# A change to a kernel

A Trainium2 kernel in Tile for eight cores. Each change is traced through the code before it is run; then its result is given, and at the end why.

## The inputs

From the reference program:

~~~python
kernel_name = 'mk_cond_seq_d1_seqx_r2_3b6518'
_drawn_inputs = setup_float32
def setup_float32(seed: int=0):
    np.random.seed(seed)
    _w = jnp.asarray
    def _rec_inputs():
        import jax
        import jax.numpy as jnp
        _rk = jax.random.key(0)
        x = -0.000125 + 0.9999 * jax.random.normal(jax.random.fold_in(_rk, 1), (4, 1024, 1024), jnp.float32)
        _lenS = 1024 - jax.random.randint(jax.random.fold_in(_rk, 7), (4,), 0, max(1, 1024 // 4) + 1, jnp.int32)
        _lenS2 = 1024 - jax.random.randint(jax.random.fold_in(_rk, 8), (4,), 0, max(1, 1024 // 4) + 1, jnp.int32)
        cond_2048 = 0.00782532 + 1.00527 * jax.random.normal(jax.random.fold_in(_rk, 11), (4, 1024), jnp.float32)
        return (x, cond_2048)
    x, cond_2048 = _rec_inputs()
    def _L0_cond_setup():
        import jax, jax.numpy as jnp
        import numpy as np
        B, T, LATENT, FFN, TEMB = (4, 2048, 128, 512, 1024)
        D = 8 * LATENT
        LN_EPS = 1e-05
        def _layernorm(h, g, b):
            mu = jnp.mean(h, axis=-1, keepdims=True)
            var = jnp.mean(jnp.square(h - mu), axis=-1, keepdims=True)
            return (h - mu) * jax.lax.rsqrt(var + LN_EPS) * g + b
        key = jax.random.key(0)
        ks = jax.random.split(key, 12)
        s1 = 1.0 / np.sqrt(LATENT)
        s2 = 1.0 / np.sqrt(FFN)
        sd = 1.0 / np.sqrt(D)
        st = 1.0 / np.sqrt(TEMB)
        return {'x': jax.random.normal(ks[0], (B, T, D), dtype=jnp.float32), 'emb': jax.random.normal(ks[1], (B, TEMB), dtype=jnp.float32), 'W1': jax.random.uniform(ks[2], (8, LATENT, FFN), jnp.float32, -s1, s1), 'b1': jax.random.uniform(ks[3], (8, FFN), jnp.float32, -s1, s1), 'W2': jax.random.uniform(ks[4], (8, FFN, LATENT), jnp.float32, -s2, s2), 'b2': jax.random.uniform(ks[5], (8, LATENT), jnp.float32, -s2, s2), 'emb_W': jax.random.uniform(ks[6], (TEMB, 2 * D), jnp.float32, -st, st), 'emb_b': jax.random.uniform(ks[7], (2 * D,), jnp.float32, -st, st), 'ln_g': jnp.ones((D,), jnp.float32), 'ln_b': jnp.zeros((D,), jnp.float32), 'out_W': jax.random.uniform(ks[8], (D, D), jnp.float32, -sd, sd), 'out_b': jax.random.uniform(ks[9], (D,), jnp.float32, -sd, sd)}
    _L0_cond_all = _L0_cond_setup()
    _L0_cond_in = {k: v for k, v in _L0_cond_all.items() if k in ('W1', 'b1', 'W2', 'b2', 'emb_W', 'emb_b', 'ln_g', 'ln_b', 'out_W', 'out_b')}
    del _L0_cond_all
    return {'x': x, 'cond_2048': cond_2048, 'L0_cond_W1': _L0_cond_in['W1'], 'L0_cond_b1': _L0_cond_in['b1'], 'L0_cond_W2': _L0_cond_in['W2'], 'L0_cond_b2': _L0_cond_in['b2'], 'L0_cond_emb_W': _L0_cond_in['emb_W'], 'L0_cond_emb_b': _L0_cond_in['emb_b'], 'L0_cond_ln_g': _L0_cond_in['ln_g'], 'L0_cond_ln_b': _L0_cond_in['ln_b'], 'L0_cond_out_W': _L0_cond_in['out_W'], 'L0_cond_out_b': _L0_cond_in['out_b']}
def setup_float32(seed=0):
    import zlib
    import numpy as np
    out = dict(_drawn_inputs(seed))
    spreads = {'L0_cond_ln_g': (1.0, 0.2), 'L0_cond_ln_b': (0.0, 0.1)}
    factors = {'L0_cond_emb_b': 6.371, 'L0_cond_out_b': 3.407}
    for name, (base, spread) in spreads.items():
        noise = np.random.default_rng([zlib.crc32(name.encode()), seed]).standard_normal(out[name].shape)
        drawn = base * np.exp(spread * noise) if base else spread * noise
        out[name] = jnp.asarray(drawn.astype(out[name].dtype))
    for name, factor in factors.items():
        out[name] = (out[name] * factor).astype(out[name].dtype)
    return out
def setup_inputs():
    return {k: jnp.asarray(v).astype(jnp.bfloat16) for k, v in setup_float32(0).items()}
~~~

## The kernel

This version passes the check below.

~~~python
import numpy as np
from concourse import bass, masks, mybir
from concourse.libnrt import (
    PhysicalAddress,
    get_dma_mask_from_physical,
    logical_to_physical_core_id,
)
BF = mybir.dt.bfloat16
F32 = mybir.dt.float32
ACT = mybir.ActivationFunctionType
ALU = mybir.AluOpType
ET = mybir.EngineType
ALL = ("core_a", "core_b", "hbm")
GROUPS = [[0], [1, 2], [3]]
MODE = {(0, 1): "D", (0, 3): "D", (0, 5): "P", (0, 7): "P"}
LAT = 0.2
PRIO = {}
PIECES = {t: [(0, 512), (512, 512)] for t in range(3)}
PIECES[0] = [(0, 256), (256, 256), (512, 512)]
PIECES[3] = [(0, 512), (512, 256), (768, 256)]
NPIECE = sum(len(p) for p in PIECES.values())
def input_shard_spec():
    return {
        "x": (("core_a", "core_b"), "hbm", None),
        "L0_cond_emb_W": (None, ALL),
        "L0_cond_emb_b": (ALL,),
    }
class Plan:
    def __init__(self, slots):
        self.tasks = {}
        self.slots = slots
    def add(self, name, eng, dur, deps, prio, fn, take=None, free=None, at=0.0):
        self.tasks[name] = dict(
            name=name, eng=eng, dur=dur, deps=deps, prio=PRIO.get(name, prio), fn=fn, take=take,
            free=free, at=at,
        )
    def order(self):
        end, free_at, out = {}, {}, []
        released = {k: [0.0] * n for k, n in self.slots.items()}
        waits = {n: len(set(t["deps"])) for n, t in self.tasks.items()}
        users = {}
        for n, t in self.tasks.items():
            for d in set(t["deps"]):
                users.setdefault(d, []).append(n)
        ready = {}
        def arm(n):
            t = self.tasks[n]
            r = t["at"]
            for d in t["deps"]:
                e = self.tasks[d]["eng"]
                r = max(r, end[d] + (LAT if e != t["eng"] else 0.13 if e == "DVE" else 0.0))
            ready[n] = r + {"LINK": 0.9, "ODMA": 1.6}.get(t["eng"], 0.0)
        for n, w in waits.items():
            if not w:
                arm(n)
        while ready:
            best = None
            for n, r in ready.items():
                t = self.tasks[n]
                if t["take"]:
                    if not released[t["take"]]:
                        continue
                    r = max(r, released[t["take"]][0])
                s = max(r, free_at.get(t["eng"], 0.0))
                key = (round(s, 1), t["prio"], n)
                if best is None or key < best[0]:
                    best = (key, s, n)
            if best is None:
                break
            _, s, n = best
            t = self.tasks[n]
            del ready[n]
            if t["take"]:
                released[t["take"]].pop(0)
            end[n] = s + t["dur"]
            free_at[t["eng"]] = end[n]
            if t["free"]:
                released[t["free"]].append(end[n] + LAT)
                released[t["free"]].sort()
            out.append(n)
            for u in users.get(n, ()):
                waits[u] -= 1
                if not waits[u]:
                    arm(u)
        return out, end
def kernel(tc, ins, outs):
    nc = tc.nc
    x = ins["x"]
    out = outs[0][:, :, :].rearrange("b t d -> (b t) d").rearrange("(r t p) d -> p r t d", r=8, p=128)
    W1, W2 = ins["L0_cond_W1"], ins["L0_cond_W2"]
    oWv = ins["L0_cond_out_W"][:, :].rearrange("(k p) n -> p k n", p=128)
    EPS = 1e-5
    with (
        tc.sbuf_pool(name="const", bufs=1) as cp,
        tc.sbuf_pool(name="work", bufs=2) as wp,
        tc.psum_pool(name="ps", bufs=2) as ps,
    ):
        xt = [cp.tile([128, 1024], BF, name=f"xt{t}") for t in range(4)]
        xTg = [cp.tile([128, 8, 128 * len(G)], BF, name=f"xTg{g}") for g, G in enumerate(GROUPS)]
        w1 = [cp.tile([128, 2, 512], BF, name=f"w1_{i}") for i in range(4)]
        w2 = [cp.tile([128, 2, 4, 128], BF, name=f"w2_{i}") for i in range(4)]
        ow = [cp.tile([128, 8, 512], BF, name=f"ow{h}") for h in range(2)]
        ew = cp.tile([128, 8, 256], BF, name="ew")
        b2pad = cp.tile([128, 1024], BF, name="b2pad")
        ones128 = cp.tile([128, 128], BF, name="ones128")
        embb = cp.tile([1, 256], BF, name="embb")
        cnd = cp.tile([32, 128], BF, name="cnd")
        gb4 = cp.tile([4, 2, 256], BF, name="gb4")
        warm = cp.tile([128, 512], BF, name="warm")
        selH = cp.tile([8, 8, 128], BF, name="selH")
        rows = cp.tile([4, 2, 256], BF, name="rows")
        b1row = cp.tile([1, 4096], BF, name="b1row")
        b1n = cp.tile([8, 512], BF, name="b1n")
        ident = cp.tile([128, 128], BF, name="ident")
        ones = cp.tile([1, 256], BF, name="ones")
        mhalf = cp.tile([128, 1], F32, name="mhalf")
        b2bc = cp.tile([128, 1024], BF, name="b2bc")
        obbc = cp.tile([128, 1024], BF, name="obbc")
        b1T = cp.tile([128, 4, 8], F32, name="b1T")
        cT = cp.tile([128, 4, 8], F32, name="cT")
        ct = cp.tile([128, 4, 8], F32, name="ct")
        semb = cp.tile([128, 8, 4, 2], BF, name="semb")
        esrc = cp.tile([8, 256], BF, name="esrc")
        edst = cp.tile([8, 256], BF, name="edst")
        Abc = cp.tile([128, 1024], BF, name="Abc")
        Cbc = cp.tile([128, 1024], BF, name="Cbc")
        ysb = [cp.tile([128, 1024], BF, name=f"ysb{t}") for t in range(4)]
        st = [cp.tile([128, 2, 6], F32, name=f"st{t}") for t in range(4)]
        mv = [cp.tile([128, 2], F32, name=f"mv{t}") for t in range(4)]
        rs = [cp.tile([128, 1], F32, name=f"rs{t}") for t in range(4)]
        sT = [cp.tile([128, 8, 128], BF, name=f"sT{t}") for t in range(4)]
        osb = [[cp.tile([128, n], BF, name=f"osb{t}_{c}") for c, n in PIECES[t]] for t in range(4)]
        big = [[cp.tile([128, 8, n], BF, name=f"big{t}_{c}") for c, n in PIECES[t]] for t in range(4)]
        with (
            tc.manual_schedule(engines={ET.PE, ET.Activation, ET.DVE, ET.Pool, ET.SP}),
            tc.collective(
                replica_groups=[list(range(8))], shared_outs=[b[:] for row in big for b in row] + [edst[:]],
                sems=NPIECE + 1,
            ) as cc,
        ):
            def ld_w(i):
                nc.sync.dma_start(out=w1[i][:], in_=W1[2 * i : 2 * i + 2].rearrange("e l f -> l e f"))
                nc.sync.dma_start(
                    out=w2[i][:], in_=W2[2 * i : 2 * i + 2].rearrange("e (p c) l -> p e c l", c=4)
                )
            def ld_x(t):
                nc.sync.dma_start(out=xt[t][:], in_=x[0, t * 128 : t * 128 + 128, :])
            ld_x(0)
            nc.vector.memset(b2pad[:], 0.0)
            nc.scalar.dma_start(
                out=cnd[:], in_=ins["cond_2048"][:, :].rearrange("b (c p) -> (b c) p", p=128)
            )
            nc.scalar.dma_start(out=b1n[:], in_=ins["L0_cond_b1"][:, :])
            nc.scalar.dma_start(out=b2pad[0:1, :], in_=ins["L0_cond_b2"][:, :].flatten().unsqueeze(0))
            nc.scalar.dma_start(out=b1row[:], in_=ins["L0_cond_b1"][:, :].flatten().unsqueeze(0))
            nc.scalar.preload_act_table(ACT.Gelu)
            nc.vector.memset(warm[:], 0.0)
            nc.vector.memset(ones[:], 1.0)
            nc.vector.memset(ones128[:], 1.0)
            nc.vector.memset(mhalf[:], -0.5)
            masks.make_identity(nc, ident[:])
            ld_w(0)
            nc.gpsimd.dma_start(
                out=gb4[:, 0, :], in_=ins["L0_cond_ln_g"][:].rearrange("(r c) -> r c", c=256)
            )
            nc.gpsimd.dma_start(
                out=gb4[:, 1, :], in_=ins["L0_cond_ln_b"][:].rearrange("(r c) -> r c", c=256)
            )
            nc.gpsimd.dma_start(out=embb[:], in_=ins["L0_cond_emb_b"][:].unsqueeze(0))
            ld_w(1)
            ld_w(2)
            nc.sync.dma_start(
                out=ew[:], in_=ins["L0_cond_emb_W"][:, :].rearrange("(c p) n -> p c n", p=128)
            )
            ld_w(3)
            ld_x(1)
            ld_x(2)
            P = Plan({"h": 3, "y": 2, "o": 2, "t": 1, "hT": 6})
            add = P.add
            xat = [3.1, 11.8, 12.6, 14.8]
            AT_EDST = 14.3
            AT_OB = 15.4
            wat = [4.6, 6.2, 7.8, 11.0]
            tl = {}
            def b2b(h):
                def pe():
                    p = tl["b2", h] = ps.tile([128, 512], F32, name="o", tag="o")
                    nc.tensor.matmul(
                        p[:], lhsT=ones128[:], rhs=b2pad[:, h * 512 : h * 512 + 512], start=True, stop=True
                    )
                def ev():
                    nc.scalar.copy(b2bc[:, h * 512 : h * 512 + 512], tl["b2", h][:])
                add(f"b2p{h}", "PE", 0.43, ["warm1"], -19 + h / 10, pe, take="o", at=4.9)
                add(f"b2e{h}", "ACT", 0.48, [f"b2p{h}"], 0, ev, free="o")
            def cnd_pe():
                p = tl["cnd"] = ps.tile([128, 64], BF, name="o", tag="o")
                nc.tensor.transpose(p[:, 0:32], cnd[:], ident[0:32, 0:32])
                for c in range(4):
                    nc.tensor.transpose(p[:, 32 + 8 * c : 40 + 8 * c], b1n[:, c::4], ident[0:8, 0:8])
            def cnd_ev():
                p = tl["cnd"]
                nc.vector.tensor_copy(b1T[:], p[:, 32:64].rearrange("p (c e) -> p c e", c=4))
                nc.vector.tensor_scalar(
                    cT[:], p[:, 0:32].rearrange("p (b c) -> p b c", b=4), 0.5, None, ALU.mult
                )
            def sel_ev():
                nc.vector.tensor_scalar(
                    selH[:], ident[0:8, 0:8].unsqueeze(2).broadcast_to([8, 8, 128]), 0.5, None, ALU.mult
                )
            def semb_ev():
                for d in range(2):
                    nc.vector.scalar_tensor_tensor(
                        semb[:, :, :, d].rearrange("p c b -> p b c"), ct[:], 1.0, cT[:], ALU.add, ALU.mult
                    )
            def warm_pe(n):
                def f():
                    p = ps.tile([128, 512], F32, name="y", tag="y", bufs=2)
                    for _ in range(n):
                        nc.tensor.matmul(p[:], lhsT=warm[:, 0:128], rhs=warm[:], start=True, stop=True)
                return f
            add("warm0", "PE", 2.56, [], -20, warm_pe(6), take="y", free="y", at=0.6)
            add("warm1", "PE", 0.43, ["xp01"], -20, warm_pe(1), take="y", free="y")
            b2b(0)
            b2b(1)
            add("cndp", "PE", 0.3, ["warm1"], -18.95, cnd_pe, take="o", at=3.9)
            add("cnde", "DVE", 0.2, ["cndp"], 0, cnd_ev, free="o")
            add("cndt", "ACT", 0.2, ["cnde"], 0, lambda: nc.scalar.activation(ct[:], cT[:], ACT.Tanh))
            add("semb", "DVE", 0.3, ["cndt"], 5, semb_ev)
            def eo_pe():
                p = tl["eo"] = ps.tile([8, 256], F32, name="o", tag="o")
                for c in range(8):
                    nc.tensor.matmul(
                        p[:], lhsT=semb[:, c].rearrange("p b d -> p (b d)"), rhs=ew[:, c, :],
                        start=(c == 0), stop=False,
                    )
                nc.tensor.matmul(p[:], lhsT=ones[:, 0:8], rhs=embb[:], start=False, stop=True)
            def eo_send():
                inc = cc.remote_dma_broadcast_einops(
                    edst[:], esrc[:], remote_sem=cc.sems[NPIECE],
                    rearrange="R (S p) c -> S (R p) c", sizes={"p": 1},
                )
                cc.wait_inc(cc.sems[NPIECE], inc, acquire=[edst[:]])
                for late in (xt[3][0:1, 0:1], obbc[0:1, 0:1], ow[0][0:1, 0, 0:1], ow[1][0:1, 0, 0:1]):
                    nc.gpsimd.memset(late, 0.0)
                ld_x(3)
                nc.sync.dma_start(
                    out=obbc[:], in_=ins["L0_cond_out_b"][:].unsqueeze(0).broadcast_to([128, 1024])
                )
                for h in range(2):
                    nc.sync.dma_start(out=ow[h][:], in_=oWv[:, :, h * 512 : h * 512 + 512])
            def row_ev():
                for j in range(2):
                    nc.vector.scalar_tensor_tensor(
                        rows[:, j, :], edst[0:4, :], 1.0, gb4[:, j, :], ALU.add, ALU.mult
                    )
            def bc_pe(i):
                def f():
                    p = tl["bc", i] = ps.tile([128, 2, 256], F32, name="o", tag="o")
                    for q in range(2):
                        r = (i % 2) * 2 + q
                        nc.tensor.matmul(
                            p[:, q, :], lhsT=selH[0:4, r, :], rhs=rows[:, i // 2, :],
                            start=True, stop=(i < 2),
                        )
                        if i >= 2:
                            nc.tensor.matmul(
                                p[:, q, :], lhsT=selH[:, 4 + r, :], rhs=edst[:], start=False, stop=True
                            )
                return f
            def bc_ev(i):
                dst = (Abc if i < 2 else Cbc)[:, (i % 2) * 512 : (i % 2) * 512 + 512]
                return lambda: nc.scalar.copy(dst, tl["bc", i][:])
            add("eop", "PE", 1.2, ["semb"], -5, eo_pe, take="o", at=9.4)
            add("eoe", "DVE", 0.33, ["eop"], -5, lambda: nc.vector.tensor_copy(esrc[:], tl["eo"][:]), free="o")
            add("eos", "Pool", 1.4, ["eoe"], -5, eo_send)
            add("sel", "DVE", 0.6, [], 3, sel_ev, at=1.8)
            add("row", "DVE", 0.7, ["eos", "sel"], -5, row_ev, at=AT_EDST)
            for i in range(4):
                add(f"bcp{i}", "PE", 0.27 if i < 2 else 0.54, ["row"], -5, bc_pe(i), take="o")
                add(f"bce{i}", "ACT", 0.48, [f"bcp{i}"], -5, bc_ev(i), free="o")
            tile_g = {t: (g, j) for g, G in enumerate(GROUPS) for j, t in enumerate(G)}
            def xpose(t):
                g, j = tile_g[t]
                def pe(h):
                    def f():
                        if h == 0:
                            tl["x", t] = ps.tile([128, 8, 128], BF, name="tp", tag="t", bufs=1)
                        for e in range(h * 4, h * 4 + 4):
                            nc.tensor.transpose(
                                tl["x", t][:, e, :], xt[t][:, e * 128 : e * 128 + 128], ident[:]
                            )
                    return f
                def ev(h):
                    ks = slice(h * 4, h * 4 + 4)
                    dst, src = xTg[g][:, ks, j * 128 : j * 128 + 128], tl["x", t][:, ks, :]
                    return nc.scalar.copy(dst, src) if t == 0 and h else nc.vector.tensor_copy(dst, src)
                d = 0.43 if t == 0 else 0.27
                for h in range(2):
                    add(
                        f"xp{t}{h}", "PE", d, [f"xp{t}0"] if h else [], 10 * g - 1, pe(h),
                        take=None if h else "t", at=xat[t],
                    )
                add(f"xe{t}0", "DVE", 0.34, [f"xp{t}0"], -1, lambda: ev(0))
                add(
                    f"xe{t}1", "ACT" if t == 0 else "DVE", 0.48 if t == 0 else 0.34,
                    [f"xp{t}1", f"xe{t}0"], -1, lambda: ev(1), free="t",
                )
                def xb(h):
                    hs = slice(h * 512, h * 512 + 512)
                    return lambda: nc.gpsimd.tensor_tensor(xt[t][:, hs], xt[t][:, hs], obbc[:, hs], ALU.add)
                for h in range(2):
                    add(f"xb{t}{h}", "Pool", 1.06, [f"xp{t}1"], 10 + t, xb(h), at=AT_OB)
            def ffn(g, e):
                G = GROUPS[g]
                W = 128 * len(G)
                xe = [f"xe{t}{e // 4}" for t in G]
                pr = 10 * g + e
                per = 512 // W
                hs = []
                mode = MODE.get((g, e), "S")
                def m1(q):
                    def f():
                        if q == 0:
                            tl["hT", g, e] = wp.tile([128, 4, W], BF, name=f"hT{W}", tag="hT", bufs=6)
                        p = tl["h", g, e, q] = ps.tile([128, per, W], F32, name="h", tag="h", bufs=3)
                        for k in range(per):
                            c = q * per + k
                            if mode == "P":
                                nc.tensor.matmul(
                                    p[:, k, :], lhsT=b1row[:, e * 512 + c : e * 512 + 512 : 4],
                                    rhs=ones[:, 0:W], start=True, stop=False,
                                )
                            nc.tensor.matmul(
                                p[:, k, :], lhsT=w1[e // 2][:, e % 2, c::4], rhs=xTg[g][:, e, :],
                                start=mode != "P", stop=True,
                            )
                    return f
                def ge(q):
                    def f():
                        p, h = tl["h", g, e, q], tl["hT", g, e]
                        if mode == "P":
                            nc.scalar.activation(h[:, q * per : q * per + per, :], p[:], ACT.Gelu)
                            return
                        for k in range(per):
                            c = q * per + k
                            nc.scalar.activation(h[:, c, :], p[:, k, :], ACT.Gelu, bias=b1T[:, c, e : e + 1])
                    return f
                def bi(q):
                    def f():
                        p, h = tl["h", g, e, q], tl["hT", g, e]
                        for k in range(per):
                            c = q * per + k
                            nc.vector.tensor_scalar(
                                h[:, c, :], p[:, k, :], b1T[:, c, e : e + 1], None, ALU.add
                            )
                    return f
                def ge2():
                    h = tl["hT", g, e]
                    nc.scalar.activation(h[:], h[:], ACT.Gelu)
                nq = 4 // per
                if nq == 1:
                    add(f"hal{g}{e}", "X", 0.0, [], pr, lambda: None, take="hT")
                for q in range(nq):
                    dep = xe + (["cnde"] if q == 0 else [f"m1{g}{e}{q-1}"])
                    if nq > 1 and q == 0:
                        add(f"hal{g}{e}", "X", 0.0, [], pr, lambda: None, take="hT")
                    dep = dep + [f"hal{g}{e}"]
                    add(f"m1{g}{e}{q}", "PE", 0.54 if mode == "P" else 0.27, dep, pr, m1(q), take="h", at=wat[e // 2] - 0.8)
                    if mode == "D":
                        add(f"bi{g}{e}{q}", "DVE", per * (0.125 + W / 960), [f"m1{g}{e}{q}"], pr, bi(q), free="h")
                    else:
                        add(f"ge{g}{e}{q}", "ACT", 0.48 if mode == "P" else per * (0.144 + W / 1200), [f"m1{g}{e}{q}"], pr, ge(q), free="h")
                        hs.append(f"ge{g}{e}{q}")
                if mode == "D":
                    add(f"ge{g}{e}", "ACT", 0.05 + 4 * W / 1200, [f"bi{g}{e}{q}" for q in range(nq)], pr, ge2)
                    hs.append(f"ge{g}{e}")
                hf, qq = e // 4, e % 4
                for j, t in enumerate(G):
                    def m2(j=j, t=t):
                        h = tl["hT", g, e]
                        if qq == 0:
                            tl["y", t, hf] = ps.tile([128, 512], F32, name="y", tag="y", bufs=2)
                        y = tl["y", t, hf]
                        for c in range(4):
                            nc.tensor.matmul(
                                y[:, qq * 128 : qq * 128 + 128],
                                lhsT=h[:, c, j * 128 : j * 128 + 128],
                                rhs=w2[e // 2][:, e % 2, c, :],
                                start=(c == 0), stop=(c == 3),
                            )
                    deps = hs + ([f"m2{g}{e-1}{t}"] if e else []) + ([f"m2{g}{e}{G[0]}"] if j else [])
                    add(
                        f"m2{g}{e}{t}", "PE", 0.27, deps, pr - 0.5, m2,
                        take="y" if qq == 0 else None,
                        free="hT" if j == len(G) - 1 else None, at=wat[e // 2],
                    )
                    if qq == 3:
                        def ye(t=t):
                            y = ysb[t][:, hf * 512 : hf * 512 + 512]
                            nc.vector.tensor_tensor(
                                y, tl["y", t, hf][:], b2bc[:, hf * 512 : hf * 512 + 512], ALU.add
                            )
                        def ys(t=t):
                            nc.vector.bn_stats(st[t][:, hf, :], ysb[t][:, hf * 512 : hf * 512 + 512])
                        add(f"ye{t}{hf}", "DVE", 0.63, [f"m2{g}{e}{t}", "b2e1"], -2, ye, free="y")
                        add(f"ys{t}{hf}", "DVE", 0.63, [f"ye{t}{hf}"], -1, ys)
            def post(t):
                def la():
                    nc.vector.bn_aggr(mv[t][:], st[t][:].rearrange("p a b -> p (a b)"))
                    nc.vector.tensor_scalar(rs[t][:], mv[t][:, 1:2], EPS, None, ALU.add)
                def lp():
                    nc.gpsimd.tensor_tensor(rs[t][:], rs[t][:], mhalf[:], ALU.pow)
                def lz():
                    nc.vector.tensor_scalar(
                        ysb[t][:], ysb[t][:], mv[t][:, 0:1], rs[t][:], ALU.subtract, ALU.mult
                    )
                def mod(h, m, op):
                    y = ysb[t][:, h * 512 : h * 512 + 512]
                    return lambda: nc.vector.tensor_tensor(y, y, m[:, h * 512 : h * 512 + 512], op)
                def tp(h):
                    def f():
                        if h == 0:
                            tl["z", t] = ps.tile([128, 8, 128], BF, name="tp", tag="t", bufs=1)
                        for e in range(h * 4, h * 4 + 4):
                            nc.tensor.transpose(
                                tl["z", t][:, e, :], ysb[t][:, e * 128 : e * 128 + 128], ident[:]
                            )
                    return f
                def th(h):
                    ks = slice(h * 4, h * 4 + 4)
                    return lambda: nc.scalar.activation(sT[t][:, ks, :], tl["z", t][:, ks, :], ACT.Tanh)
                def s(h):
                    ks = slice(h * 4, h * 4 + 4)
                    return lambda: nc.vector.scalar_tensor_tensor(
                        sT[t][:, ks, :], sT[t][:, ks, :], 1.0, tl["z", t][:, ks, :], ALU.add, ALU.mult
                    )
                def o(i, a):
                    c, n = PIECES[t][i]
                    h, c = c // 512, c % 512
                    def f():
                        if a == 0:
                            tl["o", t, i] = ps.tile([128, 512], F32, name="o", tag="o")
                        p = tl["o", t, i]
                        for k in range(a * 4, a * 4 + 4):
                            nc.tensor.matmul(
                                p[:, 0:n], lhsT=sT[t][:, k, :], rhs=ow[h][:, k, c : c + n],
                                start=(k == 0), stop=(k == 7),
                            )
                    return f
                def oe(i):
                    c, n = PIECES[t][i]
                    return lambda: nc.vector.tensor_tensor(
                        osb[t][i][:], tl["o", t, i][:, 0:n], xt[t][:, c : c + n], ALU.add
                    )
                add(f"la{t}", "DVE", 0.3, [f"ys{t}0", f"ys{t}1"], -2, la)
                add(f"lz{t}", "DVE", 0.46, [f"lp{t}"], -3, lz)
                add(f"lp{t}", "Pool", 0.6, [f"la{t}"], -9, lp)
                for h in range(2):
                    add(f"ma{t}{h}", "DVE", 0.33, [f"lz{t}", f"bce{h}"], -3 + h / 10, mod(h, Abc, ALU.mult))
                    add(f"mc{t}{h}", "DVE", 0.33, [f"ma{t}{h}", f"bce{2 + h}"], -3 + h / 10, mod(h, Cbc, ALU.add))
                    add(f"tp{t}{h}", "PE", 0.27, [f"mc{t}{h}"] + ([f"tp{t}0"] if h else []), -5, tp(h), take=None if h else "t")
                    add(f"th{t}{h}", "ACT", 0.48, [f"tp{t}{h}"], -5, th(h))
                    add(f"s{t}{h}", "DVE", 0.6, [f"th{t}{h}"] + ([f"s{t}0"] if h else []), -4, s(h), free="t" if h else None)
                for i, (c, n) in enumerate(PIECES[t]):
                    h, w = c // 512, n / 512
                    for a in range(2):
                        deps = [f"s{t}{a}"] + ([f"o{t}{i}0"] if a else [])
                        add(
                            f"o{t}{i}{a}", "PE", 1.05 * w, deps, 100 + 10 * t + i, o(i, a),
                            take="o" if a == 0 else None, at=21.7 if h else 18.6,
                        )
                    add(f"oe{t}{i}", "DVE", 0.06 + 0.54 * w, [f"o{t}{i}1", f"xb{t}{h}"], 0, oe(i), free="o")
                    deps = [f"oe{t}{i}"]
                    if t or i:
                        deps.append(f"sd{t}{i - 1}" if i else f"sd{t - 1}{len(PIECES[t - 1]) - 1}")
                    add(f"sd{t}{i}", "Pool", 0.3, deps, 0, lambda i=i: send(t, i))
                    add(f"p2{t}{i}", "LINK", 2.1 * w, [f"sd{t}{i}"], 0, None)
                    add(f"out{t}{i}", "ODMA", 2.91 * w, [f"p2{t}{i}"], 0, None)
            def send(t, i):
                c, n = PIECES[t][i]
                sem = cc.sems[sum(len(PIECES[u]) for u in range(t)) + i]
                for arm in tc.SwitchCoreId([ET.Pool, ET.SP], n=128):
                    rank = arm.logical % 8
                    base = arm.logical - rank
                    phys = [
                        logical_to_physical_core_id(base + s, arm.node_id_4, trn_type="TRN2")
                        for s in range(8)
                    ]
                    if rank == 0:
                        if (t, i) == (0, 0):
                            cc.wait_entry_barrier(synchronizes=[])
                        got = sum(
                            bin(get_dma_mask_from_physical(phys[s], phys[0])).count("1")
                            for s in range(1, 8)
                        )
                        cc.wait_inc(sem, got, acquire=[big[t][i][:, 1:8, :]])
                        nc.sync.dma_start(out=out[:, 0, t, c : c + n], in_=osb[t][i][:])
                        nc.sync.dma_start(out=out[:, 1:8, t, c : c + n], in_=big[t][i][:, 1:8, :])
                    else:
                        pa = PhysicalAddress.from_phys(phys[0], node_id=arm.node_id_4)
                        cc.remote_dma(
                            big[t][i][:, rank, :], osb[t][i][:], remote_sem=sem, pid=pa.pnc,
                            routing_id=pa.rid,
                            dma_engine_mask=get_dma_mask_from_physical(phys[rank], phys[0]),
                        )
            for t in range(4):
                xpose(t)
            for g in range(len(GROUPS)):
                for e in range(8):
                    ffn(g, e)
            for t in range(4):
                post(t)
            names, end = P.order()
            for n in names:
                if P.tasks[n]["fn"]:
                    P.tasks[n]["fn"]()
~~~

## The check

Each version is built for the chip and then run in the instruction-level simulator with its race detector on. The run must end, and the outputs must be finite and agree with the reference within bounds. A version can fail by a data race, a semaphore race, a deadlock, NaN or inf, wrong values, a read of memory that it has not written, or a refusal by the build. The simulator fills memory that was never written with NaN and refuses most reads of bytes that still belong to an earlier tile. Tile gives a tile its slot at its first write; tiles of one tag take their slots in the order in which the code first writes them, while other ready work may be reordered; a deadlock over slots is found when the kernel is built.

## Change 1, to the kernel above

~~~diff
--- before.py
+++ after.py
@@ -102,17 +102,16 @@
         ow = [cp.tile([128, 8, 512], BF, name=f"ow{h}") for h in range(2)]
         ew = cp.tile([128, 8, 256], BF, name="ew")
         b2pad = cp.tile([128, 1024], BF, name="b2pad")
-        ones128 = cp.tile([128, 128], BF, name="ones128")
-        embb = cp.tile([1, 256], BF, name="embb")
+        ones128 = cp.tile([128, 256], BF, name="ones128")
+        embb = cp.tile([128, 256], BF, name="embb")
         cnd = cp.tile([32, 128], BF, name="cnd")
         gb4 = cp.tile([4, 2, 256], BF, name="gb4")
         warm = cp.tile([128, 512], BF, name="warm")
-        selH = cp.tile([8, 8, 128], BF, name="selH")
-        rows = cp.tile([4, 2, 256], BF, name="rows")
-        b1row = cp.tile([1, 4096], BF, name="b1row")
+        selH = cp.tile([128, 8, 128], BF, name="selH")
+        rows = cp.tile([128, 2, 256], BF, name="rows")
+        b1pad = cp.tile([128, 4096], BF, name="b1pad")
         b1n = cp.tile([8, 512], BF, name="b1n")
         ident = cp.tile([128, 128], BF, name="ident")
-        ones = cp.tile([1, 256], BF, name="ones")
         mhalf = cp.tile([128, 1], F32, name="mhalf")
         b2bc = cp.tile([128, 1024], BF, name="b2bc")
         obbc = cp.tile([128, 1024], BF, name="obbc")
@@ -121,7 +120,7 @@
         ct = cp.tile([128, 4, 8], F32, name="ct")
         semb = cp.tile([128, 8, 4, 2], BF, name="semb")
         esrc = cp.tile([8, 256], BF, name="esrc")
-        edst = cp.tile([8, 256], BF, name="edst")
+        edst = cp.tile([128, 256], BF, name="edst")
         Abc = cp.tile([128, 1024], BF, name="Abc")
         Cbc = cp.tile([128, 1024], BF, name="Cbc")
         ysb = [cp.tile([128, 1024], BF, name=f"ysb{t}") for t in range(4)]
@@ -134,7 +133,7 @@
         with (
             tc.manual_schedule(engines={ET.PE, ET.Activation, ET.DVE, ET.Pool, ET.SP}),
             tc.collective(
-                replica_groups=[list(range(8))], shared_outs=[b[:] for row in big for b in row] + [edst[:]],
+                replica_groups=[list(range(8))], shared_outs=[b[:] for row in big for b in row] + [edst[0:8, :]],
                 sems=NPIECE + 1,
             ) as cc,
         ):
@@ -146,19 +145,23 @@
             def ld_x(t):
                 nc.sync.dma_start(out=xt[t][:], in_=x[0, t * 128 : t * 128 + 128, :])
             ld_x(0)
-            nc.vector.memset(b2pad[:], 0.0)
             nc.scalar.dma_start(
                 out=cnd[:], in_=ins["cond_2048"][:, :].rearrange("b (c p) -> (b c) p", p=128)
             )
             nc.scalar.dma_start(out=b1n[:], in_=ins["L0_cond_b1"][:, :])
-            nc.scalar.dma_start(out=b2pad[0:1, :], in_=ins["L0_cond_b2"][:, :].flatten().unsqueeze(0))
-            nc.scalar.dma_start(out=b1row[:], in_=ins["L0_cond_b1"][:, :].flatten().unsqueeze(0))
             nc.scalar.preload_act_table(ACT.Gelu)
             nc.vector.memset(warm[:], 0.0)
-            nc.vector.memset(ones[:], 1.0)
+            nc.vector.memset(b2pad[:], 0.0)
+            nc.scalar.dma_start(out=b2pad[0:1, :], in_=ins["L0_cond_b2"][:, :].flatten().unsqueeze(0))
             nc.vector.memset(ones128[:], 1.0)
             nc.vector.memset(mhalf[:], -0.5)
+            nc.vector.memset(embb[:], 0.0)
+            nc.vector.memset(selH[:], 0.0)
+            nc.vector.memset(rows[:], 0.0)
+            nc.vector.memset(edst[:], 0.0)
             masks.make_identity(nc, ident[:])
+            nc.gpsimd.memset(b1pad[:], 0.0)
+            nc.gpsimd.dma_start(out=b1pad[0:1, :], in_=ins["L0_cond_b1"][:, :].flatten().unsqueeze(0))
             ld_w(0)
             nc.gpsimd.dma_start(
                 out=gb4[:, 0, :], in_=ins["L0_cond_ln_g"][:].rearrange("(r c) -> r c", c=256)
@@ -166,7 +169,7 @@
             nc.gpsimd.dma_start(
                 out=gb4[:, 1, :], in_=ins["L0_cond_ln_b"][:].rearrange("(r c) -> r c", c=256)
             )
-            nc.gpsimd.dma_start(out=embb[:], in_=ins["L0_cond_emb_b"][:].unsqueeze(0))
+            nc.gpsimd.dma_start(out=embb[0:1, :], in_=ins["L0_cond_emb_b"][:].unsqueeze(0))
             ld_w(1)
             ld_w(2)
             nc.sync.dma_start(
@@ -186,7 +189,7 @@
                 def pe():
                     p = tl["b2", h] = ps.tile([128, 512], F32, name="o", tag="o")
                     nc.tensor.matmul(
-                        p[:], lhsT=ones128[:], rhs=b2pad[:, h * 512 : h * 512 + 512], start=True, stop=True
+                        p[:], lhsT=ones128[:, 0:128], rhs=b2pad[:, h * 512 : h * 512 + 512], start=True, stop=True
                     )
                 def ev():
                     nc.scalar.copy(b2bc[:, h * 512 : h * 512 + 512], tl["b2", h][:])
@@ -205,7 +208,7 @@
                 )
             def sel_ev():
                 nc.vector.tensor_scalar(
-                    selH[:], ident[0:8, 0:8].unsqueeze(2).broadcast_to([8, 8, 128]), 0.5, None, ALU.mult
+                    selH[0:8, :, :], ident[0:8, 0:8].unsqueeze(2).broadcast_to([8, 8, 128]), 0.5, None, ALU.mult
                 )
             def semb_ev():
                 for d in range(2):
@@ -233,13 +236,13 @@
                         p[:], lhsT=semb[:, c].rearrange("p b d -> p (b d)"), rhs=ew[:, c, :],
                         start=(c == 0), stop=False,
                     )
-                nc.tensor.matmul(p[:], lhsT=ones[:, 0:8], rhs=embb[:], start=False, stop=True)
+                nc.tensor.matmul(p[:], lhsT=ones128[:, 0:8], rhs=embb[:], start=False, stop=True)
             def eo_send():
                 inc = cc.remote_dma_broadcast_einops(
-                    edst[:], esrc[:], remote_sem=cc.sems[NPIECE],
+                    edst[0:8, :], esrc[:], remote_sem=cc.sems[NPIECE],
                     rearrange="R (S p) c -> S (R p) c", sizes={"p": 1},
                 )
-                cc.wait_inc(cc.sems[NPIECE], inc, acquire=[edst[:]])
+                cc.wait_inc(cc.sems[NPIECE], inc, acquire=[edst[0:8, :]])
                 for late in (xt[3][0:1, 0:1], obbc[0:1, 0:1], ow[0][0:1, 0, 0:1], ow[1][0:1, 0, 0:1]):
                     nc.gpsimd.memset(late, 0.0)
                 ld_x(3)
@@ -251,7 +254,7 @@
             def row_ev():
                 for j in range(2):
                     nc.vector.scalar_tensor_tensor(
-                        rows[:, j, :], edst[0:4, :], 1.0, gb4[:, j, :], ALU.add, ALU.mult
+                        rows[0:4, j, :], edst[0:4, :], 1.0, gb4[:, j, :], ALU.add, ALU.mult
                     )
             def bc_pe(i):
                 def f():
@@ -259,7 +262,7 @@
                     for q in range(2):
                         r = (i % 2) * 2 + q
                         nc.tensor.matmul(
-                            p[:, q, :], lhsT=selH[0:4, r, :], rhs=rows[:, i // 2, :],
+                            p[:, q, :], lhsT=selH[:, r, :], rhs=rows[:, i // 2, :],
                             start=True, stop=(i < 2),
                         )
                         if i >= 2:
@@ -327,8 +330,8 @@
                             c = q * per + k
                             if mode == "P":
                                 nc.tensor.matmul(
-                                    p[:, k, :], lhsT=b1row[:, e * 512 + c : e * 512 + 512 : 4],
-                                    rhs=ones[:, 0:W], start=True, stop=False,
+                                    p[:, k, :], lhsT=b1pad[:, e * 512 + c : e * 512 + 512 : 4],
+                                    rhs=ones128[:, 0:W], start=True, stop=False,
                                 )
                             nc.tensor.matmul(
                                 p[:, k, :], lhsT=w1[e // 2][:, e % 2, c::4], rhs=xTg[g][:, e, :],
~~~

### Trace

1. Hunks in order.
   - Tiles: `ones128` widens to [128, 256]. `embb`, `selH`, `rows` and `edst` become 128 partitions tall. `b1row` becomes `b1pad` [128, 4096]. `ones` goes.
   - `shared_outs`: names `edst[0:8, :]` in place of `edst[:]`.
   - Preamble: the `b2pad` memset and its load move down. DVE memsets of `embb`, `selH`, `rows` and `edst` are added. Pool gains a `b1pad` memset and its load; `embb` loads row 0 only.
   - `b2b`, `sel_ev`, `eo_pe`, `eo_send`, `row_ev`, `bc_pe`, `m1`: slices follow the new shapes, and the K=1, K=4 and K=8 matmuls become K=128.
   - PSUM tags, semaphores and `Plan` entries are untouched.

2. Space. A [1, 4096] bf16 tile already reserves 8192 bytes on every partition, so `b1pad` costs nothing more. `embb`, `rows`, `edst` and `selH` keep their free sizes. `ones128` gains 256 bytes and `ones` returns 512. No growth.

3. `b2pad`. Order is now `memset(b2pad[:], 0.0)`, then `scalar.dma_start(out=b2pad[0:1, :]`. Can the zero land over the loaded row? Both are local accesses of one tile, memset written first, so Tile puts a wait on the DMA. Rows 1 to 127 are zero, and `ones128[:, 0:128]` sums the column to b2. Unchanged result.

4. `b1pad`. Pool zeroes 128 × 4096, then a Pool-issued DMA fills row 0, a write after a write that Tile orders. The matmul reads `b1pad[:, e * 512 + c : e * 512 + 512 : 4]`: for e=5, c=0 the columns are 2560, 2564, …, 3068, which is 128 of them; for e=7, c=3 they are 3587 to 4095. The last index fits. `ones128[:, 0:W]` has W=128, because both P entries of `MODE` lie in group 0. K is 128 on both sides. Row 0 contributes b1 and the others 1·0.

5. `embb`. The DVE memset precedes the Pool DMA of row 0 in code. `lhsT=ones128[:, 0:8]` is [128, 8] and `rhs=embb[:]` is [128, 256], giving [8, 256], the shape of `tl["eo"]`. The flags stay `start=False, stop=True` after eight matmuls of the same group. Sound.

6. `selH` and `rows`. `sel_ev` writes `selH[0:8, :, :]` after the full memset on DVE; `row_ev` writes `rows[0:4, j, :]` after its memset. Is that same-engine order enough? The Trainium skill's Vector engine page says the DRAIN after every DVE op does not make a same-engine read-after-write safe; for these writes after a write Tile emits the wait, since the tiles are tracked. In `bc_pe`, for i=0, q=0, r=0: `selH[:, 0, :]` is 0.5 on partition 0 and zero elsewhere, and `rows[:, 0, :]` is zero below partition 3. For i=3, q=1, r=3: `selH[:, 3, :]` picks row 3, `selH[:, 7, :]` picks row 7 of `edst`. Partitions 4 to 7 of `rows` are zero, so the wider K adds nothing.

7. `edst`, read side. `rhs=edst[:]` now reads 128 rows. Rows 8 to 127 come only from `nc.vector.memset(edst[:], 0.0)`, an ordinary local dependency that Tile covers. Rows 0 to 7 come from the peers and are acquired by `cc.wait_inc(cc.sems[NPIECE], inc, acquire=[edst[0:8, :]])`. No NaN reaches the product.

8. `edst`, write side. The memset also covers rows 0 to 7, which are in `shared_outs`. Who else writes those bytes? Every core, by `cc.remote_dma_broadcast_einops(edst[0:8, :], esrc[:], ...)`. The writes landing on core A are issued by core B, so A's local tracking cannot hold them back. Something must travel from A's memset to B's send.

9. What could carry that order? B's send follows B's `esrc` (`eoe`), which depends on B's own conditioning vector and weights, none of it on A. The remaining edge is A's readiness as a member of `tc.collective(...)`. That context opens, with `shared_outs` declared, before `ld_x(0)`; the memset is traced afterwards, inside it. A readiness signal tied to accesses made before the context opens says nothing of a later DVE memset. The only printed `cc.wait_entry_barrier(synchronizes=[])` sits in `send` on rank 0, after `eos`, and names no buffer.

10. Might the semaphore wait close it? `wait_inc` runs on A after arrival; it can order A's readers behind the data and, by tracking, A's wait behind A's memset, but B's DMA needs neither. Might time close it? The memset is early in DVE's stream, while `eop` is planned from 9.4 and arrival at 14.3; a gap in the plan is no order between cores. In the passing kernel no local memset or other compute instruction writes `edst` before arrival, so the question is new.

11. The code that emits the readiness signal is not shown. No printed line places it behind the memset.

12. The rest. Pool's new memset sits before the `gb4` loads with no wait on later work, and the added DVE memsets wait on nothing, so no cycle appears. The scalar queue's moved load waits for one early memset. `edst[0:4, :]` and `gb4` both start at partition 0, so the DVE quadrant rule holds. The einops destination is still [8, 256].

13. Weighing. Values, shapes, space and local ordering hold. The one fault found is the local zeroing of `edst[0:8, :]` against the peers' remote writes to those bytes, with no printed edge from the memset to the remote sender. A detector that goes by ordering rather than by time is expected to report this as a data race. The doubt is whether the collective's unseen readiness signal is issued late enough to cover the memset.

Verdict before the run: it fails with a data race (chance of passing: 30 in 100).

### Result

The version failed with a data race.

~~~text
concourse.bass_interp.WorkerRaceCondition: Worker process crashed during simulation: 1 (exit code 1), 3 (exit code 1), 4 (exit code 1), 5 (exit code 1), 6 (exit code 1), 7 (exit code 1), 8 (exit code 1)
Worker 1 raised bass_rust.RaceCondition: Multi-core race on edst_140: prior op issued by core 0, current op issued by core 1 (detected on core 0)
WRITE(edst_140) without proper synchronization with prior op WRITE(edst_140) which is core 0 DVE instruction #8, but this WRITE is only synchronized with core 0 DVE instructions through #0.
Prior Instruction I-200 : DVE Memset wait:S[DMAHOSTGEN0_88]>=16 out=[dt.uint32@edst_140_set:[[128, 128], [1, 128]]] mode=Const constant=0  update:S[DVE_88]++1 layer=timed_kernel
Current Instruction I-355 :  PL RemoteDMABroadcastHostgenTriggerAnt wait:S[monotonic_255]>=R[Pool_monotonic_255_cnt] out=[dt.bfloat16@edst_140_set:[[256, 8], [1, 256]]] in=[dt.bfloat16@esrc_139_set:[[256, 8], [1, 256]]] contiguous_bytes=512 remote_sem=111 remote_sem_name=collective_10_88 local_sem_update=SyncUpdate(sync_type='semaphore', id=133, ant_name='DMAHOSTGEN1_88', update_mode='sem-add-imm', update_value=16, update_reg=None) src_stride_d=262144 src_stride_i=0 src_stride_j=0 dst_stride_s=262144 dst_stride_i=0 dst_stride_j=0 dim_i=1 dim_j=1 dst_shared=False cce=0 cce_dtype=0 replica_group [cut]
Prior Instruction Traceback:
File "kernel.py", line 161, in kernel
nc.vector.memset(edst[:], 0.0)
Current Instruction Traceback:
File "kernel.py", line 519, in kernel
P.tasks[n]["fn"]()
File "kernel.py", line 241, in eo_send
inc = cc.remote_dma_broadcast_einops(
~~~

## Trying a fix

Step 8 found it: the prior op, core 0's DVE Memset #8, is `nc.vector.memset(edst[:], 0.0)`; the current op is core 1's broadcast, synchronized through #0. A separate [8, 256] landing tile, never written locally, removes the pair; a DVE copy preserves the padded K=128 operand.

~~~diff
--- before.py
+++ after.py
@@ -122,4 +122,5 @@
         esrc = cp.tile([8, 256], BF, name="esrc")
         edst = cp.tile([128, 256], BF, name="edst")
+        eland = cp.tile([8, 256], BF, name="eland")
         Abc = cp.tile([128, 1024], BF, name="Abc")
         Cbc = cp.tile([128, 1024], BF, name="Cbc")
@@ -134,5 +135,5 @@
             tc.manual_schedule(engines={ET.PE, ET.Activation, ET.DVE, ET.Pool, ET.SP}),
             tc.collective(
-                replica_groups=[list(range(8))], shared_outs=[b[:] for row in big for b in row] + [edst[0:8, :]],
+                replica_groups=[list(range(8))], shared_outs=[b[:] for row in big for b in row] + [eland[:]],
                 sems=NPIECE + 1,
             ) as cc,
@@ -240,8 +241,8 @@
             def eo_send():
                 inc = cc.remote_dma_broadcast_einops(
-                    edst[0:8, :], esrc[:], remote_sem=cc.sems[NPIECE],
+                    eland[:], esrc[:], remote_sem=cc.sems[NPIECE],
                     rearrange="R (S p) c -> S (R p) c", sizes={"p": 1},
                 )
-                cc.wait_inc(cc.sems[NPIECE], inc, acquire=[edst[0:8, :]])
+                cc.wait_inc(cc.sems[NPIECE], inc, acquire=[eland[:]])
                 for late in (xt[3][0:1, 0:1], obbc[0:1, 0:1], ow[0][0:1, 0, 0:1], ow[1][0:1, 0, 0:1]):
                     nc.gpsimd.memset(late, 0.0)
@@ -253,7 +254,8 @@
                     nc.sync.dma_start(out=ow[h][:], in_=oWv[:, :, h * 512 : h * 512 + 512])
             def row_ev():
+                nc.vector.tensor_copy(edst[0:8, :], eland[:])
                 for j in range(2):
                     nc.vector.scalar_tensor_tensor(
-                        rows[0:4, j, :], edst[0:4, :], 1.0, gb4[:, j, :], ALU.add, ALU.mult
+                        rows[0:4, j, :], eland[0:4, :], 1.0, gb4[:, j, :], ALU.add, ALU.mult
                     )
             def bc_pe(i):
~~~

Peers now write only the landing tile, which no local instruction writes. `row_ev` reads it behind the acquired count, and Tile orders memset, copy and matmul on `edst`. Values stay the same, since bf16 is copied to bf16. The tile adds 512 bytes per partition, which leaves room by the printed shapes. The risk left is a fault hidden by the early stop, such as in the padded matmuls or moved loads; their traced order and shapes hold. Chance of passing: 90 in 100.

The patched version passed the check.

The run confirms that a landing tile free of the memset removes the race and that the padded operand still gives right values; the patched version was not run on a chip. It cures the fault and keeps K=128, giving up 512 bytes per partition and adding a DVE copy. "never written locally" is too strong: each core's own broadcast writes there too. "Peers now write only the landing tile" is false, since peers also write `big`.

## Why change 1 failed

The deciding rule, from the message, is that a remote write must be ordered after the receiver's earlier write of the same bytes. In the passing kernel no memset or other compute instruction wrote `edst` before arrival.

The memset stands early in DVE's stream, while `eop` carries `at=9.4` and `AT_EDST` is 14.3, planning figures and not an order. No printed run shows harm on a chip, but nothing printed rules it out: a memset that came late would zero rows that a peer had already written.

The trace in hindsight. The forecast was right, and steps 8 and 9 decided it. Step 10 rightly denied that `wait_inc` holds the peer's DMA. Two steps hold a false statement. Step 10 says that "`wait_inc` runs on A after arrival"; by default it executes nothing and makes A's later accesses of the acquired buffer wait for the count. Step 12 says that "the added DVE memsets wait on nothing"; the message shows the `edst` memset with `wait:S[DMAHOSTGEN0_88]>=16`. Neither changes the verdict. Steps 9 and 11 left the unseen readiness signal open; the message settles that doubt, since the order that the sender has does not reach the memset. The patched version needs nothing of that signal beyond what the passing kernel needed, because its memset and the pushes touch different tiles.

To carry over. When a change adds a local initialisation of a buffer that peers push into, check that the write precedes a signal that the senders wait for; the receiver's own `wait_inc` does not order it.
